# A change to a kernel

A Trainium2 kernel in raw Bass. Each change is traced through the code before it is run; then its result is given, and at the end why.

## The inputs

From the reference program:

~~~python
kernel_name = 'mk_gnn_resnorm_d4_gnn_r16_336a2b'
~~~

The reference program's inputs, by name, type and shape:

~~~text
x: float32 [6250, 64]
src: int32 [206250]
dst: int32 [206250]
edge_attr_64: float32 [206250, 64]
L0_gnn_W1: float32 [64, 64]
L0_gnn_b1: float32 [64]
L0_gnn_W2: float32 [64, 64]
L0_gnn_b2: float32 [64]
L1_gnn_We1: float32 [192, 128]
L1_gnn_be1: float32 [128]
L1_gnn_We2: float32 [128, 64]
L1_gnn_be2: float32 [64]
L1_gnn_Wn1: float32 [128, 128]
L1_gnn_bn1: float32 [128]
L1_gnn_Wn2: float32 [128, 64]
L1_gnn_bn2: float32 [64]
L2_gnn_W_key: float32 [64, 64]
L2_gnn_b_key: float32 [64]
L2_gnn_W_query: float32 [64, 64]
L2_gnn_b_query: float32 [64]
L2_gnn_W_value: float32 [64, 64]
L2_gnn_b_value: float32 [64]
L2_gnn_W_skip: float32 [64, 64]
L2_gnn_b_skip: float32 [64]
~~~

## The kernel

This version passes the check below. Parts that the changes do not touch are left out, as marked.

~~~python
import concourse.bass as bass
from concourse import mybir
from contextlib import ExitStack
N = 6250
E = 206250
D = 64
H = 128
P = 128
NB = -(-N // P)
NP = NB * P
FULL = N // NB
REST = N - FULL * NB
GROUP = 7
STEPS = NB // GROUP
EP = 125
# ... lines 16 to 21 stand in the diff
FT = WT // FCH
CH = 7
NC = NB // CH
# ... lines 25 to 29 left out
def build(nc, x, src, dst, feat, W1, b1, W2, b2, We1, be1, We2, be2, Wn1, bn1, Wn2, bn2,
# ... lines 31 to 40 left out
    with ctx:
# ... lines 42 to 57 left out
        def carve(kb, n, dt=f32, parts=P):
            a = int(kb * 256)
            size = {f32: 4, i32: 4, bf16: 2}[dt] * n
            b = a + -(-size // 4)
            assert b * 4 <= ARENA, (kb, n)
            v = arena[0:parts, a:b]
            return v if dt is f32 else v.bitcast(dt)[:, 0:n]
        XA = sb("XA", [P, NB, D + 2])
        XR = XA[:, :, 0:D]
# ... lines 67 to 70 left out
        SK = sb("SK", [P, NB, D])
# ... lines 72 to 94 left out
        isrc = carve(26, ET, i32, EP)
        idst = carve(33, ET, i32, EP)
        gcol = sb("gcol", [EP, 2], i32)
        scol = sb("scol", [EP, 1])
        slot = sb("slot", [EP, 1])
        sidx = sb("sidx", [EP, 1], i32)
        rowid = sb("rowid", [EP, 1])
        dup = sb("dup", [EP, 2])
        eq = sb("eq", [EP, EP])
        eqlow = sb("eqlow", [EP, EP])
        msg = sb("msg", [EP, H + 1])
        msg2 = sb("msg2", [EP, H])
        tot = sb("tot", [EP, H + 1])
        ft = sb("ft", [EP, D])
        ftT = sb("ftT", [D, EP])
# ... lines 110 to 114 left out
        ones_col = sb("ones_col", [P, 1])
        wcol = sb("wcol", [P, NB])
# ... lines 117 to 119 left out
        cnt = sb("cnt", [P, NB])
# ... lines 121 to 132 left out
        spare_room = SK[:, :, :].rearrange("p b f -> p (b f)")
        fwin = [spare_room[:, i * FT * D:(i + 1) * FT * D] for i in range(2)]
        sidx_w = spare_room[:, 2 * FT * D:2 * FT * D + NB * WT].bitcast(i32)
        srcw = carve(26, NB * WT, i32)
        dstw = carve(33, NB * WT, i32)
# ... lines 138 to 144 left out
        before = carve(87, NB * WT, bf16)
# ... lines 146 to 148 left out
        wpay = [carve(54 + 7 * i, 2 * NB * WT, bf16) for i in range(2)]
        fit = carve(44, GROUP * WT)
        srow = carve(45, GROUP * WT)
# ... lines 152 to 159 stand in the diff
        cs_c = [carve(68 + 2 * c, CH * P, bf16) for c in range(NC)]
        ptab = carve(76, NB * (D + 1))
        pres = carve(89, NB * (D + 1))
# ... lines 163 to 183 left out
        PS = ctx.enter_context(nc.psum_tensor("PS", [P, 8 * 512], f32))
        weights_in = sem("weights_in")
        edges_in = sem("edges_in")
        edges2_in = sem("edges2_in")
        x_in = sem("x_in")
        pool_const = sem("pool_const")
        dve_step = sem("dve_step")
        tab_ready = sem("tab_ready")
# ... lines 192 to 197 left out
        fold_kept = sem("fold_kept")
# ... lines 199 to 212 left out
        out_stored = sem("out_stored")
        const_ready = sem("const_ready")
        counted = sem("counted")
        start_made = sem("start_made")
        start_ready = sem("start_ready")
        window_in = sem("window_in")
        slot_step = sem("slot_step")
# ... lines 220 to 300 left out
        WEIGHTS = 16 * 25
# ... lines 302 to 320 left out
        TILES = {k: ET * sum(j < k for j in GENERAL) for k in range(7)}
        DONE = {k: sum(j < k for j in GENERAL) + 1 for k in range(7)}
        VSTEPS = {k: ET * sum(OWN_STEPS[j] for j in GENERAL if j < k) for k in range(7)}
        BY_DST = [True, False, True, False, True, True, False]
# ... lines 325 to 330 stand in the diff
            if c % 2:
                eng.wait_ge(cs_kept_v, w * (NC // 2) + (c // 2 + 1))
            else:
                eng.wait_ge(cs_kept, w * (NC - NC // 2) + (c // 2 + 1))
        def blocks(eng, body):
            body(0, 0, first=True)
            body(1, 1)
            body(2, 0)
            with eng.Fori(2, NB // 2 + 1) as i:
                body(i * 2 - 1, 1)
# ... lines 341 to 346 stand in the diff
                               (wpq[0:D, 0:H], We1[D:2 * D, :]), (wpq[0:D, H:2 * H], We1[2 * D:3 * D, :]),
                               (we2[:, :], We2), (wn1a[:, :], Wn1[0:D, :]), (wn2[:, :], Wn2),
                               (wkq[0:D, 0:D], Wk), (wkq[0:D, D:2 * D], Ws),
                               (wkq[0:D, 2 * D:3 * D], Wq), (wkq[0:D, 3 * D:4 * D], Wv)):
                    sp.dma_start(to, of).then_inc(weights_in, 16)
                    n += 16
                for to, of in ((w1x[D:D + 1, :], b1), (w2x[D:D + 1, :], b2), (wpq[D:D + 1, 0:H], be1),
                               (wkq[D:D + 1, 0:D], bk), (wkq[D:D + 1, D:2 * D], bs),
                               (wkq[D:D + 1, 2 * D:3 * D], bq), (wkq[D:D + 1, 3 * D:4 * D], bv)):
                    sp.dma_start(to, of.rearrange("(a n) -> a n", a=1)).then_inc(weights_in, 16)
                    n += 16
                sp.wait_ge(weights_clear, 3)
                sp.dma_start(wn1x[0:D, :], Wn1[D:2 * D, :]).then_inc(weights_in, 16)
                sp.dma_start(wn1x[D:D + 1, :], bn1.rearrange("(a n) -> a n", a=1)).then_inc(weights_in, 16)
                sp.dma_start(be2c[:, D + 1:D + 2], be2.rearrange("(n a) -> n a", a=1)).then_inc(weights_in, 16)
                n += 48
                for h in range(2):
                    sp.dma_start(wtwo[h * D:(h + 1) * D, :], We1[0:D, :]).then_inc(weights_in, 16)
                    n += 16
# ... lines 366 to 383 stand in the diff
                    .then_inc(filled[int(i > 0)], 16)
            sp.wait_ge(tab_ready, 1)
            sp.dma_start(nodes(tab[0]), TB).then_inc(tab_stored, 16)
# ... lines 387 to 389 left out
            def store_counts(w):
                for c in range(NC):
                    at = slice(c * CH * P, (c + 1) * CH * P)
                    sp.wait_ge(ct_kept, w * NC + (c + 1))
                    sp.dma_start(cnt_t[bass.ds(w, 1), :, at].rearrange("a p n -> p (a n)"), ct_c[c]).then_inc(cnt_stored[c], 16)
                    wait_cs(sp, w, c)
                    sp.dma_start(cnt_s[bass.ds(w, 1), :, at].rearrange("a p n -> p (a n)"), cs_c[c]).then_inc(cnt_stored[c], 16)
            with sp.Fori(0, NB) as w:
# ... lines 398 to 401 left out
            fast = sp.value_load(flag_i[0:1, 0:1], min_val=0, max_val=1)
            def product(k):
# ... lines 404 to 409 left out
                def load(w):
                    for c in range(NC):
                        if not isinstance(w, int) or w > 0 or n > 0:
                            sp.wait_ge(ring_used, w * NC + (n * NB * NC + c + 1 - NC))
                        sp.dma_start(cring[c], counts[bass.ds(w, 1), :, c * CH * P:(c + 1) * CH * P].rearrange("a p n -> p (a n)"))\
                            .then_inc(ring_in[c], 16)
                load(0)
                with sp.Fori(1, NB) as w:
# ... lines 418 to 425 left out
            def slots(k):
# ... lines 427 to 433 left out
                def load(w):
# ... lines 435 to 437 left out
                    for c in range(NC):
                        if not isinstance(w, int):
                            sp.wait_ge(pre_made, w * NC + (m * GB + c + 1 - NC))
                        for kk, to in ((0, selS[c]), (1, selT[c])):
                            row = slot_rows[bass.ds(w, 1), kk * NB + c * CH:kk * NB + (c + 1) * CH, :]
                            sp.dma_start(to, row.rearrange("a k s -> a (k s)").to_broadcast((P, CH * P))).then_inc(slot_in[c], 16)
                        if k == 4:
                            fs = feat_slot.rearrange("(w p b) f -> w p (b f)", w=NB, p=P)
                            sp.dma_start(fslot[c], fs[bass.ds(w, 1), :, c * CH * D:(c + 1) * CH * D].rearrange("a p n -> p (a n)"))\
                                .then_inc(slot_in[c], 16)
                def store(w):
                    sp.wait_ge(zb_kept, w + (m * NB + 1))
                    sp.dma_start(acc[k][bass.ds(w * P, P), :], ystage[:, 0:w_]).then_inc(y_stored, 16)
                load(0)
                with sp.Fori(1, NB) as w:
# ... lines 453 to 457 left out
            def general(k):
# ... lines 459 to 463 left out
                sp.dma_start(isrc, src.rearrange("(p t) -> p t", p=EP)).then_inc(edges2_in, 16)
                sp.dma_start(idst, dst.rearrange("(p t) -> p t", p=EP)).then_inc(edges2_in, 16)
                if k == 4:
                    ftv = feat.rearrange("(p t) f -> p t f", p=EP)
                    with sp.Fori(0, ET) as t:
                        sp.wait_ge(tile_done, t + (TILES[4] + DONE[4]))
                        sp.dma_start(ft[:, :], ftv[:, bass.ts(t, 1), :].rearrange("p a f -> p (a f)")).then_inc(ft_in, 16)
                sp.wait_ge(added[k], 16 * ET)
                sp.dma_start(AG[:, 0:NB * w], nodes(acc[k][0:NP, :])).then_inc(agg_in_general, 16)
            for k in range(7):
                w = W_TAB[k]
                if k > 0:
                    sp.wait_ge(tab_ready, k + 1)
# ... lines 477 to 490 left out
                        (slots if k in SLOT_PASSES else product)(k)
                    with sp.If(1 - fast):
                        general(k)
# ... lines 494 to 503 stand in the diff
            pool.wait_ge(weights_clear, 1)
            pool.memset(wpq[D:D + 1, H:2 * H], 0.0).then_inc(weights_clear, 1)
# ... lines 506 to 508 left out
            pool.memset(SK[:, :, :], 0.0).then_inc(pool_const, 1)
# ... lines 510 to 521 left out
            def general(k):
                w = W_TAB[k]
                pool.wait_ge(tab_stored, TAB_STORES[k])
                idx = lambda c: bass.IndirectOffsetOnAxis(ap=gcol[:, c:c + 1].bitcast(u32), axis=0)
                pool.wait_ge(zeroed, 16 * k + 16)
                pool.memset(mark[:, k:k + 1], 0.0).then_inc(tile_done, 1)
                with pool.Fori(0, ET) as t:
# ... lines 529 to 538 left out
                    pool.indirect_dma_start(acc[k], bass.IndirectOffsetOnAxis(ap=sidx[:, 0:1].bitcast(u32), axis=0),
                                            tot[:, 0:w], None, compute_op=ALU.add).then_inc(added[k], 16)
# ... lines 541 to 543 left out
            def last_parts():
                n = CH * W_TAB[5]
                def body(w, odd, first=False):
                    for c in range(NC):
                        i = (c + odd) % 2
                        pool.wait_ge(msg_mid, w * NC + (GB + c + 1))
                        pool.tensor_tensor(parts3[i][:, 2 * n:3 * n], hid[i][:, 0:n], parts3[i][:, n:2 * n], ALU.subtract)\
# ... lines 551 to 554 left out
            pool.memset(ones_col[:, :], 1.0).then_inc(const_ready, 1)
# ... lines 556 to 558 left out
            for to, step_, base in ((wcol, 1, 0), (wfirst, P, 0), (wrow, NP, -NB)):
                pool.iota(to[:, :], pattern=[[step_, NB]], base=base, channel_multiplier=0,
# ... lines 561 to 576 left out
            pool.affine_select(out=prefix3, in_=prefix3, compare_op=ALU.is_ge, fill=0.0,
                               base=-1, pattern=[[WT, RB], [1, WT]], channel_multiplier=-1).then_inc(const_ready, 1)
            pool.wait_ge(start_ready, 1)
            pool.iota(classes.rearrange("p (b t) -> p b t", b=NB), pattern=[[1, NB], [0, WT]], base=0, channel_multiplier=0,
                      allow_small_or_imprecise_dtypes=True).then_inc(const_ready, 1)
            pool.wait_ge(filled[0], 16)
            def fetch(w, c):
                h = c % 2
                first = pool.value_load(start_i[0:1, bass.ds(w, 1)], min_val=0, max_val=E - WE)
                if not isinstance(w, int) or w > 0 or c >= 2:
                    pool.wait_ge(feat_put[h], w * (FCH // 2 * FT * 16) + c // 2 * FT * 16)
                pool.dma_start(fwin[h].rearrange("p (t f) -> p t f", t=FT),
                               feat[bass.ds(first, WE), :].rearrange("(p t) f -> p t f", p=P)[:, c * FT:(c + 1) * FT, :])\
                    .then_inc(fwin_in[h], 16)
            def fetch_rows(w, odd):
# ... lines 592 to 595 left out
                pool.dma_start(sidx_p[odd][:, :], sidx_w[:, bass.ds(w * WT, WT)]).then_inc(sidx_kept, 16)
            def put_features(w, odd, more=True):
                for c in range(FCH):
# ... lines 599 to 603 left out
                    for t in range(FT):
                        n = c * FT + t
                        pool.indirect_dma_start(
                            feat_slot, bass.IndirectOffsetOnAxis(ap=sidx_p[odd][:, n:n + 1].bitcast(u32), axis=0),
# ... lines 608 to 619 left out
            with pool.Fori(1, 3) as i:
# ... lines 621 to 623 left out
            with pool.Fori(3, NB // 2) as i:
# ... lines 625 to 628 left out
            fast = pool.value_load(flag_i[0:1, 0:1], min_val=0, max_val=1)
# ... lines 630 to 633 left out
                with pool.If(1 - fast):
                    general(k)
        @block.tensor
# ... lines 637 to 643 stand in the diff
                nc.tensor.matmul(PS[:, 512:512 + H], we2T[:, :], wn1a[:, :], start=True, stop=True)
                nc.tensor.matmul(PS[0:D + 2, 1024:1024 + H], be2c[:, :], wn1a[:, :], start=True, stop=True).then_inc(fold_made, 1)
            def turn(name, i, src, wi):
                if i >= 2:
                    pe.wait_ge(xT_copied, turns_before[name] + i - 1)
                for j in range(GROUP):
                    at = i % 2 * 1024 + j * P
                    last = nc.tensor.transpose(PS[0:wi, at:at + P], src[:, i * GROUP + j, 0:wi], ident[:, :])
                last.then_inc(xT_made, 1)
            def linear(name, src, weight, wo, two=False):
                pe.wait_ge(lin_in, LIN.index(name) + 1)
                turn(name, 0, src, D + 1)
                for i in range(STEPS):
                    if i + 1 < STEPS:
                        turn(name, i + 1, src, D + 1)
# ... lines 659 to 716 left out
            def edge_pass(k):
                w = W_TAB[k]
                with pe.Fori(0, ET) as t:
                    pe.wait_ge(cols, t + (TILES[k] + 1))
                    nc.tensor.matmul(PS[0:EP, 0:EP], scol[:, 0:1].to_broadcast((EP, EP)), ident[0:EP, 0:EP],
                                     start=True, stop=True).then_inc(sT_made, 1)
                    if k == 4:
                        pe.wait_ge(ft_in, 16 * t + 16)
                        nc.tensor.matmul(PS[0:D, 1024:1024 + EP], ft[:, :], ident[0:EP, 0:EP], start=True, stop=True)\
                            .then_inc(ftT_made, 1)
                        pe.wait_ge(ftT_kept, t + 1)
                        nc.tensor.matmul(PS[0:EP, 1536:1536 + H], ftT[:, :], we1[:, 0, :], start=True, stop=True)\
                            .then_inc(fe_made, 1)
                    pe.wait_ge(eq_made, t + (TILES[k] + 1))
# ... lines 731 to 739 stand in the diff
                    if later(w, 0, 1):
                        pe.wait_ge(before_kept, w)
                    for i in range(4):
# ... lines 743 to 794 left out
                with pe.Fori(0, (NB - 3) // 2) as i:
# ... lines 796 to 800 left out
                nc.tensor.matmul(PS[0:1, 0:1], ones_col[:, :], placed1[:, :], start=True, stop=True).then_inc(total_made, 1)
            def make_counts():
                def body(w, odd, first=False):
                    for c in range(NC):
                        pe.wait_ge(hot_made, w * NC + (c + 1))
                        at = (c + odd) % 2 * 2048
                        if not first or c >= 2:
# ... lines 808 to 817 left out
            def product(k):
# ... lines 819 to 837 left out
                def by_source(w, first):
                    for c in range(NC):
                        pe.wait_ge(ring_in[c], 16 * w + 16 * (n * NB + 1))
                        for j in range(CH):
                            for s in range(3):
                                last = nc.tensor.matmul(PS[:, c * 512 + j * w_:c * 512 + (j + 1) * w_], cring[c][:, j * P:(j + 1) * P],
                                                        split[:, bass.ds(w * (3 * w_) + s * w_, w_)],
                                                        start=first and j == 0 and s == 0, stop=False, skip_group_check=True)
                        last.then_inc(ring_used, 1)
                if BY_DST[k]:
                    by_target(0)
                    with pe.Fori(1, NB) as w:
                        by_target(w)
                else:
                    by_source(0, True)
                    with pe.Fori(1, NB) as w:
                        by_source(w, False)
            def slots(k):
# ... lines 856 to 868 left out
                def meet(w, c, odd):
# ... lines 870 to 876 left out
                    for j in range(CH):
                        cut = slice(j * P, (j + 1) * P)
                        b = c * CH + j
                        to = at + (place_of[j] if k == 4 else j) * P
                        for s in range(3):
                            last = nc.tensor.matmul(PS[:, to:to + P], selS[c][:, cut],
                                                    qsplit[:, (b * 3 + s) * H:(b * 3 + s + 1) * H],
                                                    start=s == 0 and (k != 4 or j < 2), stop=False, skip_group_check=True)
                        for s in range(3):
                            last = nc.tensor.matmul(PS[:, to:to + w_], selT[c][:, cut],
                                                    dsplit[:, bass.ds(w * (3 * w_) + s * w_, w_)],
                                                    start=False, stop=k != 4 and s == 2, skip_group_check=True)
                    if k == 4:
                        for j in range(CH):
                            to = at + place_of[j] * P
                            rows = slice(half_of[j] * D, (half_of[j] + 1) * D)
                            last = nc.tensor.matmul(PS[:, to:to + P], fT[i][rows, pair_of[j] * P:(pair_of[j] + 1) * P],
# ... lines 894 to 907 left out
                def body(w, odd, first=False):
                    for c in range(NC):
                        transpose_features(w, c, odd)
                        for lag, part in ((2, meet), (4, add_up)):
                            if c >= lag:
                                part(w, c - lag, odd)
                            elif not first:
# ... lines 915 to 920 left out
                    add_up(NB - 1, c, 0)
            def fast_or_general(k):
                with pe.If(fast):
# ... lines 924 to 930 stand in the diff
            fast = pe.value_load(flag_i[0:1, 0:1], min_val=0, max_val=1)
            fast_or_general(0)
            fast_or_general(1)
# ... lines 934 to 944 left out
        def _(act):
# ... lines 946 to 951 left out
            def linear(name, to=None):
                copy_turned(name, 0, D + 1)
                for i in range(STEPS):
                    if i + 1 < STEPS:
                        copy_turned(name, i + 1, D + 1)
                    if to is None:
                        continue
                    for u in units_of_step(name, i):
# ... lines 960 to 963 left out
                        nc.scalar.activation(to[:, bs_[0]:bs_[-1] + 1, :], o, ACT.Copy).then_inc(lin_kept_q, 1)
# ... lines 965 to 976 left out
            def gates():
                with act.Fori(0, ET) as t:
                    act.wait_ge(gate_in, t + 1)
                    nc.scalar.activation(msg[:, 0:D], msg[:, 0:D], ACT.Sigmoid).then_inc(gate_out, 1)
            def place_edges():
# ... lines 982 to 997 left out
                def keep_rank(w, odd):
# ... lines 999 to 1001 left out
                    nc.scalar.activation(rank[:, bass.ds(w * WT, WT)], PS[:, 2560:2560 + WT], ACT.Copy)
# ... lines 1003 to 1005 left out
                def keep_slots(w):
# ... lines 1007 to 1010 left out
                    nc.scalar.activation(SD[:, bass.ds(w * (2 * NB), 2 * NB)], PS[:, 3072:3072 + 2 * NB], ACT.Copy)\
                        .then_inc(sd_kept, 1)
                def keep_rows(w):
                    act.wait_ge(rows_made, w + 1)
                    nc.scalar.activation(rowsT[:, bass.ds(w * P, P)], PS[0:2 * NB, 3584:3584 + P], ACT.Copy)\
# ... lines 1016 to 1029 left out
                with act.Fori(0, (NB - 3) // 2) as i:
# ... lines 1031 to 1034 left out
            def make_counts():
# ... lines 1036 to 1041 left out
                def body(w, odd, first=False, last=False):
                    for c in range(NC):
                        if c == 2 and not last:
                            repeat_slots(w + 1, 1 - odd)
                        if not first:
# ... lines 1047 to 1054 left out
                body(0, 0, first=True)
                body(1, 1)
                with act.Fori(1, NB // 2) as i:
# ... lines 1058 to 1060 left out
            def product(k):
# ... lines 1062 to 1067 left out
                with act.Fori(0, NC) as c:
                    at = bass.ds(c * CH, CH)
                    nc.scalar.activation(parts[:, at, 0, :], tabs[:, at, :], ACT.Copy).then_inc(hi_made, 1)
                with act.Fori(0, NC) as c:
                    at = bass.ds(c * CH, CH)
                    act.wait_ge(res_made, c + (n * NC + 1))
                    nc.scalar.activation(parts[:, at, 1, :], ress[:, at, :], ACT.Copy).then_inc(mid_made, 1)
                if BY_DST[k]:
# ... lines 1076 to 1082 left out
                    with act.Fori(1, NB) as w:
                        keep_first_part(w)
            def slots(k):
                m = SLOT_PASSES.index(k)
                w_ = W_TAB[k]
                for i, (tb, sp_, wd) in enumerate(((dtab, dsplit, w_), (qtab, qsplit, H))):
# ... lines 1089 to 1091 left out
                    with act.Fori(0, NC) as c:
                        nc.scalar.activation(s3[:, bass.ds(c * CH, CH), 0, :], t3[:, bass.ds(c * CH, CH), :], ACT.Copy)\
                            .then_inc(splits_hi, 1)
                    with act.Fori(0, NC) as c:
                        act.wait_ge(splits_res, c + (1 + NC * (2 * m + i)))
                        nc.scalar.activation(s3[:, bass.ds(c * CH, CH), 1, :], t3[:, bass.ds(c * CH, CH), :], ACT.Copy)\
# ... lines 1098 to 1129 left out
                def body(w, odd, first=False):
                    for c in range(NC):
# ... lines 1132 to 1134 left out
                        elif not first:
# ... lines 1136 to 1140 left out
            def fast_or_general(k):
                with act.If(fast):
                    (slots if k in SLOT_PASSES else product)(k)
# ... lines 1144 to 1149 stand in the diff
            fast = act.value_load(flag_i[0:1, 0:1], min_val=0, max_val=1)
            fast_or_general(0)
            fast_or_general(1)
# ... lines 1153 to 1169 left out
        def _(dve):
            done = [0]
            def step(ins):
                done[0] += 1
                ins.then_inc(dve_step, 1)
                dve.wait_ge(dve_step, done[0])
# ... lines 1176 to 1196 left out
            def fold_weights():
                dve.wait_ge(fold_made, 1)
                V.tensor_copy(we2T[:, :], PS[0:D, 0:H]).then_inc(fold_kept, 1)
                dve.wait_ge(fold_made, 2)
                V.tensor_copy(wfold[:, :], PS[:, 512:512 + H]).then_inc(fold_kept, 1)
                V.tensor_tensor(wn1x[:, :], wn1x[:, :], PS[0:D + 2, 1024:1024 + H], ALU.add).then_inc(fold_kept, 1)
# ... lines 1203 to 1206 left out
            def layer_norm(to=None):
                step(V.tensor_reduce(st[:, SUM, :], XR[:, :, :], AX.X, ALU.add))
                step(V.tensor_scalar(st[:, SUM, :], st[:, SUM, :], 1.0 / D, None, ALU.mult))
                step(V.tensor_tensor(XR[:, :, :], XR[:, :, :], per_node(SUM, D), ALU.subtract))
                step(V.tensor_tensor(NV[:, :, 0:D], XR[:, :, :], XR[:, :, :], ALU.mult))
                V.tensor_reduce(st[:, VAR, :], NV[:, :, 0:D], AX.X, ALU.add).then_inc(std_in, 1)
                root()
                step(V.reciprocal(st[:, TMP, :], st[:, TMP, :]))
                step(V.tensor_tensor(XR if to is None else to, XR[:, :, :], per_node(TMP, D), ALU.mult))
            def inverse(to, of):
                step(V.tensor_scalar(st[:, TMP, :], st[:, of, :], 1.0, None, ALU.max))
                step(V.reciprocal(st[:, TMP, :], st[:, TMP, :]))
                step(V.tensor_scalar(st[:, to, :], st[:, of, :], 0.0, None, ALU.is_gt))
                step(V.tensor_tensor(st[:, to, :], st[:, to, :], st[:, TMP, :], ALU.mult))
            def edge_pass(k):
                w = W_TAB[k]
                steps = OWN_STEPS[k]
                by = idst if BY_DST[k] else isrc
                dve.wait_ge(edges2_in, 32 * k + 32)
                with dve.Fori(0, ET) as t:
# ... lines 1227 to 1232 left out
                    V.tensor_copy(gcol[:, 0:1], idst[:, bass.ts(t, 1)])
                    V.tensor_copy(gcol[:, 1:2], isrc[:, bass.ts(t, 1)])
                    own(V.tensor_copy(scol[:, :], by[:, bass.ts(t, 1)]))
                    V.tensor_scalar(slot[:, :], scol[:, :], -1.0, rowid[:, :], ALU.mult, ALU.add).then_inc(cols, 1)
                    dve.wait_ge(sT_made, t + (TILES[k] + 1))
                    own(V.tensor_scalar(eq[:, :], PS[0:EP, 0:EP], scol[:, 0:1], None, ALU.is_equal))
                    own(V.tensor_tensor(eqlow[:, :], eq[:, :], lower[0:EP, 0:EP], ALU.mult))
                    own(V.tensor_reduce(dup[:, 0:1], eqlow[:, :], AX.X, ALU.max))
                    if k == 4:
                        dve.wait_ge(ftT_made, t + 1)
                        V.tensor_copy(ftT[:, :], PS[0:D, 1024:1024 + EP]).then_inc(ftT_kept, 1)
                        dve.wait_ge(gathered[k], 32 * t + 32)
                        own(V.tensor_tensor(msg[:, 0:H], msg[:, 0:H], msg2[:, :], ALU.add))
                        dve.wait_ge(fe_made, t + 1)
                        own(V.tensor_tensor(msg[:, 0:H], msg[:, 0:H], PS[0:EP, 1536:1536 + H], ALU.add))
                        own(V.tensor_scalar(msg[:, 0:H], msg[:, 0:H], 0.0, None, ALU.max))
                    elif k == 5:
                        dve.wait_ge(gathered[k], 32 * t + 32)
                        V.tensor_tensor(msg[:, 0:D], msg[:, 0:D], msg2[:, 0:D], ALU.add).then_inc(gate_in, 1)
                        dve.wait_ge(gate_out, t + 1)
                        own(V.tensor_tensor(msg[:, 0:D], msg[:, 0:D], msg2[:, D:H], ALU.mult))
                    else:
                        dve.wait_ge(gathered[k], 16 * t + 16)
                    V.scalar_tensor_tensor(sidx[:, :], dup[:, 0:1], slot[:, 0:1], scol[:, :], ALU.mult, ALU.add)\
                        .then_inc(eq_made, 1)
# ... lines 1258 to 1274 stand in the diff
                TS, STT, TT = V.tensor_scalar, V.scalar_tensor_tensor, V.tensor_tensor
                step(V.tensor_copy(t_f, srcw))
                step(TS(q_i, t_f, 1.0 / NB, None, ALU.mult))
                step(V.tensor_copy(q_f, q_i))
                step(STT(r_f, q_f, -float(NB), t_f, ALU.mult, ALU.add))
                step(TS(t_f, r_f, 0.0, None, ALU.is_lt))
                step(TT(q_f, q_f, t_f, ALU.subtract))
                step(STT(r_f, t_f, float(NB), r_f, ALU.mult, ALU.add))
                step(TS(t_f, r_f, float(NB), None, ALU.is_ge))
                step(TT(q_f, q_f, t_f, ALU.add))
                step(STT(r_f, t_f, -float(NB), r_f, ALU.mult, ALU.add))
                step(TS(pay[:, 0, :], q_f, 1.0, None, ALU.add))
                by_w = lambda a: a.rearrange("p (w t) -> p w t", w=NB)
                over = lambda a: a[:, :].rearrange("p (w a) -> p w a", a=1).to_broadcast((P, NB, WT))
                step(V.tensor_copy(t_f, dstw))
                step(TT(by_w(t_f), by_w(t_f), over(wfirst), ALU.subtract))
                step(TS(q_f, t_f, 0.0, None, ALU.is_ge))
                step(STT(q_f, t_f, float(P - 1), q_f, ALU.is_le, ALU.mult))
                step(TS(pay[:, 1, :], t_f, 1.0, None, ALU.add))
                step(STT(t_f, r_f, 1.0, q_f, ALU.add, ALU.mult))
                step(TS(class_b, t_f, -1.0, None, ALU.add))
                step(TT(by_w(r_f), by_w(r_f), over(wrow), ALU.add))
                def match_classes(w, odd):
# ... lines 1298 to 1300 left out
                    TT(ohx[odd].rearrange("p (b t) -> p b t", b=NB),
                       class_b[:, bass.ds(w * WT, WT)].rearrange("p (a t) -> p a t", a=1).to_broadcast((P, NB, WT)),
                       classes.rearrange("p (b t) -> p b t", b=NB), ALU.is_equal).then_inc(oh_made, 1)
                def pick_before(w, odd):
# ... lines 1305 to 1307 left out
                    for n, ins in enumerate((
                            lambda: TT(prod, before, ohx[odd], ALU.mult),
                            lambda: TT(prod[:, 0:24 * WT], prod[:, 0:24 * WT], prod[:, 24 * WT:48 * WT], ALU.add))):
                        ins().then_inc(slot_step, 1)
                        dve.wait_ge(slot_step, w * 2 + (NB + n + 1))
                    TT(prod[:, 0:12 * WT], prod[:, 0:12 * WT], prod[:, 12 * WT:24 * WT], ALU.add).then_inc(prod_made, 1)
# ... lines 1314 to 1321 left out
                def weigh(w, odd):
# ... lines 1323 to 1325 left out
                    for k in range(2):
                        last = TT(wpay[odd][:, k * NB * WT:(k + 1) * NB * WT].rearrange("p (b t) -> p b t", b=NB),
                                  ohx[odd].rearrange("p (b t) -> p b t", b=NB),
                                  pay[:, k, bass.ds(w * WT, WT)].rearrange("p (a t) -> p a t", a=1).to_broadcast((P, NB, WT)),
                                  ALU.mult)
                    last.then_inc(pay_made, 1)
                def put_rows(g):
# ... lines 1333 to 1337 left out
                    step(STT(fit, rank[:, at], float(SLOTS), fit, ALU.is_le, ALU.mult, accum_out=placed[:, g:g + 1]))
                    step(STT(srow, rank[:, at], float(NB), r_f[:, at], ALU.mult, ALU.add))
                    step(STT(srow, srow, spare[:, 0:1], fit, ALU.subtract, ALU.mult))
                    TS(sidx_w[:, at], srow, spare[:, 0:1], None, ALU.add).then_inc(srow_made, GROUP)
# ... lines 1342 to 1354 left out
                V.tensor_reduce(placed1[:, :], placed[:, :], AX.X, ALU.add).then_inc(placed_ready, 1)
                dve.wait_ge(total_made, 1)
                V.tensor_scalar(flag_i[:, :], PS[0:1, 0:1], float(E), None, ALU.is_equal).then_inc(flag_ready, 1)
            def make_counts():
                def one_hots(w, c, odd, first):
                    if not first:
# ... lines 1361 to 1363 left out
                    for k, to in ((0, ohs_c[c]), (1, oht_c[c])):
                        at = (k * NB + c * CH) * 4
                        last = V.tensor_tensor(
                            to.rearrange("p (b s a) -> p b s a", b=CH, a=4),
# ... lines 1368 to 1370 left out
                def keep(w, c, odd, first):
                    if c % 2 == 0:
                        return
                    if not first:
# ... lines 1375 to 1386 left out
            def product(k):
# ... lines 1388 to 1393 left out
                with dve.Fori(0, NC) as c:
                    at = bass.ds(c * CH, CH)
                    dve.wait_ge(hi_made, c + (n * NC + 1))
                    V.tensor_tensor(ress[:, at, :], tabs[:, at, :], parts[:, at, 0, :], ALU.subtract).then_inc(res_made, 1)
                with dve.Fori(0, NC) as c:
                    at = bass.ds(c * CH, CH)
                    dve.wait_ge(mid_made, c + (n * NC + 1))
                    V.tensor_tensor(parts[:, at, 2, :], ress[:, at, :], parts[:, at, 1, :], ALU.subtract).then_inc(split_made, 1)
                if BY_DST[k]:
                    m = sum(BY_DST[j] for j in PRODUCTS[:n])
                    with dve.Fori(0, NB) as w:
                        dve.wait_ge(ya_kept, w + (m * NB + 1))
                        dve.wait_ge(ring_used, w * NC + (n * NB * NC + NC))
                        V.tensor_tensor(ysum[:, bass.ds(w * w_, w_)], y0[:, 0:w_], PS[:, 512:512 + w_], ALU.add).then_inc(yb_kept, 1)
# ... lines 1408 to 1416 left out
            def slots(k):
                m = SLOT_PASSES.index(k)
                w_ = W_TAB[k]
                for i, (tb, sp_, wd) in enumerate(((dtab, dsplit, w_), (qtab, qsplit, H))):
                    t3 = tb[:, 0:NB * wd].rearrange("p (b f) -> p b f", b=NB)
                    s3 = sp_[:, 0:NB * 3 * wd].rearrange("p (b s f) -> p b s f", b=NB, s=3)
                    with dve.Fori(0, NC) as c:
                        at = bass.ds(c * CH, CH)
                        dve.wait_ge(splits_hi, c + (1 + NC * (2 * m + i)))
                        V.tensor_tensor(t3[:, at, :], t3[:, at, :], s3[:, at, 0, :], ALU.subtract).then_inc(splits_res, 1)
                    with dve.Fori(0, NC) as c:
                        at = bass.ds(c * CH, CH)
                        dve.wait_ge(splits_mid, c + (1 + NC * (2 * m + i)))
                        V.tensor_tensor(s3[:, at, 2, :], t3[:, at, :], s3[:, at, 1, :], ALU.subtract).then_inc(splits_lo, 1)
# ... lines 1431 to 1434 left out
                def select_sums(w, c):
                    if later(w, 0, 1):
                        dve.wait_ge(agg_made, w * NC + (m * GB + c + 1 - NC))
                    V.tensor_tensor(sumT[c].rearrange("p (b s) -> p b s", b=CH),
                                    SD[:, bass.ds(w * (2 * NB) + (NB + c * CH), CH)].rearrange("p (b a) -> p b a", a=1)
# ... lines 1440 to 1442 left out
                def gate(w, c, odd):
# ... lines 1444 to 1449 left out
                    V.tensor_tensor(h3, h3, pre3[:, :, D:H], ALU.mult).then_inc(pre_free, 1)
                def residual(w, c, odd):
                    i = (c + odd) % 2
                    dve.wait_ge(*((pre_free, w * NC + (c + 1)) if k == 4 else (msg_hi, w * NC + (c + 1))))
                    V.tensor_tensor(hid[i][:, 0:CH * w_], hid[i][:, 0:CH * w_], parts3[i][:, 0:CH * w_], ALU.subtract)\
                        .then_inc(msg_res, 1)
                def last_part(w, c, odd):
# ... lines 1457 to 1461 left out
                    V.tensor_tensor(parts3[i][:, 2 * n:3 * n], hid[i][:, 0:n], parts3[i][:, n:2 * n], ALU.subtract)\
                        .then_inc(msg_lo, 1)
                def second_part(w):
# ... lines 1465 to 1468 left out
                    V.tensor_tensor(ystage[:, 0:w_], y0[:, 0:w_], PS[:, 3584:3584 + w_], ALU.add).then_inc(zb_kept, 1)
                def body(w, odd, first=False):
                    for c in range(NC):
                        old = (w, c - 2, odd) if c >= 2 else None if first else (w - 1, NC + c - 2, 1 - odd)
# ... lines 1473 to 1480 left out
                        if c == 4 and not first:
# ... lines 1482 to 1493 left out
                    edge_pass(k)
                    dve.wait_ge(agg_in_general, 16 * k + 16)
            TB3 = TB.rearrange("p (b f) -> p b f", b=NB)
# ... lines 1497 to 1509 stand in the diff
            fast_or_general(0)
            step(V.tensor_copy(st[:, BDEG, :], sums(D + 1)[:, :, D:D + 1].rearrange("p b a -> p (b a)")))
            inverse(BINV, BDEG)
            dve.wait_ge(tab_stored, TAB_STORES[0])
            step(V.memset(TB3[:, :, D:D + 1], 1.0))
            V.tensor_tensor(TB3[:, :, 0:D], sums(D + 1)[:, :, 0:D], per_node(BINV, D), ALU.mult).then_inc(tab_ready, 1)
# ... lines 1516 to 1520 left out
            V.tensor_tensor(NW[:, :, 0:D], sums(D + 1)[:, :, 0:D], per_node(DINV, D), ALU.mult).then_inc(lin_in, 1)
            units("l0a", lambda at, o: V.tensor_scalar(NW[:, at, 0:D], o, 0.0, None, ALU.max))
            V.memset(vmark[:, :], 0.0).then_inc(tab_ready, 1)
            fast_or_general(2)
            V.tensor_tensor(NW[:, :, 0:D], sums(D), per_node(BINV, D), ALU.mult).then_inc(tab_ready, 1)
            fast_or_general(3)
            step(V.memset(NW[:, :, D:D + 1], 1.0))
            V.tensor_tensor(NW[:, :, 0:D], sums(D), per_node(DINV, D), ALU.mult).then_inc(lin_in, 1)
            units("l0b", lambda at, o: V.tensor_tensor(XR[:, at, :], XR[:, at, :], o, ALU.add))
# ... lines 1530 to 1533 left out
            V.memset(st[:, SUM, :], 0.0).then_inc(tab_ready, 1)
# ... lines 1535 to 1538 left out
            step(V.tensor_tensor(XR[:, :, :], XR[:, :, :], bn2b[:, :].rearrange("p (a f) -> p a f", a=1).to_broadcast((P, NB, D)),
                                 ALU.add))
            units("l1h", lambda at, o: V.tensor_tensor(XR[:, at, :], XR[:, at, :], o, ALU.add))
            layer_norm()
            V.memset(st[:, SUM, :], 0.0).then_inc(lin_in, 1)
            def keys_and_skips(at, o):
                V.tensor_copy(NW[:, at, 0:D], o[:, :, 0:D])
                return V.tensor_tensor(XR[:, at, :], XR[:, at, :], o[:, :, D:H], ALU.add)
            units("l2", keys_and_skips)
            dve.wait_ge(lin_kept_q, 2 * UNITS["l1pq"])
            V.memset(st[:, SUM, :], 0.0).then_inc(tab_ready, 1)
            fast_or_general(5)
            step(V.tensor_tensor(XR[:, :, :], XR[:, :, :], sums(D), ALU.add))
            layer_norm()
            step(V.tensor_scalar(st[:, DDEG, :], st[:, DDEG, :], 1.0, None, ALU.add))
            step(V.tensor_scalar(st[:, DINV, :], st[:, DDEG, :], DEG_EPS, None, ALU.add))
            step(V.reciprocal(st[:, DINV, :], st[:, DINV, :]))
            V.tensor_tensor(st[:, SUM, :], st[:, DDEG, :], st[:, DINV, :], ALU.mult).then_inc(std_in, 1)
            root()
            step(V.reciprocal(st[:, SCL, :], st[:, TMP, :]))
            step(V.tensor_tensor(SK[:, :, :], XR[:, :, :], per_node(SCL, D), ALU.mult))
            V.tensor_copy(NW[:, :, 0:D], SK[:, :, :]).then_inc(tab_ready, 1)
            step(V.tensor_tensor(st[:, SCL, :], st[:, SCL, :], st[:, DINV, :], ALU.mult))
            fast_or_general(6)
            step(V.tensor_tensor(SK[:, :, :], SK[:, :, :], sums(D), ALU.add))
            step(V.tensor_tensor(SK[:, :, :], SK[:, :, :], per_node(SCL, D), ALU.mult))
            step(V.tensor_tensor(XR[:, :, :], XR[:, :, :], SK[:, :, :], ALU.add))
            layer_norm(SK[:, :, :])
            V.memset(st[:, SUM, :], 0.0).then_inc(out_ready, 1)
_INS = ['x', 'src', 'dst', 'edge_attr_64', 'L0_gnn_W1', 'L0_gnn_b1', 'L0_gnn_W2', 'L0_gnn_b2',
# ... lines 1569 to 1589 left out
~~~

## The check

Each version is built for the chip and then run in the instruction-level simulator with its race detector on. The run must end, and the outputs must be finite and agree with the reference within bounds. A version can fail by a data race, a semaphore race, a deadlock, NaN or inf, wrong values, a read of memory that it has not written, or a refusal by the build. The simulator fills memory that was never written with NaN and refuses most reads of bytes that still belong to an earlier tile. The race detector takes semaphore waits and drains, with what follows from them, as order. Queue order serves between TensorE's matmuls and transposes, except in the row-tile case below; on another engine it does not order a compute instruction's write after an earlier compute instruction's read, whatever the distance. It also counts as data races, when nothing orders them, two engines on one PSUM bank and 32-partition quadrant, reads included; two matmuls from different row tiles of one tiling mode into one bank and quadrant; and two Pool instructions in which different Q7 cores both read or both write the same 16 partitions, the cores being counted from each operand's start partition. A wait on an engine's compute instruction covers its earlier compute instructions. Most reads of SBUF or PSUM bytes last written under another tensor's name are refused, padding included.

## Change 1, to the kernel above

~~~diff
--- before.py
+++ after.py
@@ -16,6 +16,9 @@
 ET = E // EP
 WT = 36
 WE = WT * P
+STRIDE = 10
+SAMPLES = ET // STRIDE
+EVEN = P - 16
 SLOTS = P
 FROWS = NB * NB * SLOTS
 FCH = 4
@@ -152,8 +155,8 @@
         rank = carve(134.5, NB * WT, bf16)
         rank4 = [carve(138 + i, WT * 4, bf16) for i in range(2)]
         rowsT = carve(114, NB * P, bf16, 2 * NB)
-        blk = carve(95, ET, bf16, EP)
-        prod_junk = carve(87, ET, bf16, EP)
+        blk = carve(57, SAMPLES, bf16, EP)
+        junk = carve(40, NB * SAMPLES, bf16, EP).rearrange("p (w n) -> p w n", w=NB)
         ohs_c = [carve(26 + 2 * c, CH * P, bf16) for c in range(NC)]
         oht_c = [carve(40 + 2 * c, CH * P, bf16) for c in range(NC)]
         ct_c = [carve(54 + 2 * c, CH * P, bf16) for c in range(NC)]
@@ -325,6 +328,12 @@
         nodes = lambda ap: ap.rearrange("(p b) f -> p (b f)", p=P)
         def later(w, c, n):
             return not isinstance(w, int) or w * NC + c >= n
+        def load_windows(eng, of, to):
+            eng.wait_ge(start_ready, 1)
+            for w in range(NB):
+                first = eng.value_load(start_i[0:1, w:w + 1], min_val=0, max_val=E - WE)
+                eng.dma_start(to[:, w * WT:(w + 1) * WT], of[bass.ds(first, WE)].rearrange("(p t) -> p t", p=P))\
+                    .then_inc(window_in, 16)
         def wait_cs(eng, w, c):
             if c < 0:
                 w, c = w - 1, c + NC
@@ -341,6 +350,9 @@
                 body(i * 2, 0)
         @block.sync
         def _(sp):
+            edges = dst.rearrange("(p t) -> p t", p=EP)
+            sp.dma_start(idst[0:EVEN, :], edges[0:EVEN, :]).then_inc(edges_in, 16)
+            sp.dma_start(idst[EVEN:EP, :], edges[EVEN:EP, :]).then_inc(edges_in, 16)
             n = 0
             with nc.allow_non_contiguous_dma(reason="small weights"):
                 for to, of in ((w1x[0:D, :], W1), (w2x[0:D, :], W2), (we1[:, :, :], We1.rearrange("(c d) h -> d c h", c=3)),
@@ -366,18 +378,12 @@
                 sp.dma_start(bn2b[:, :], bn2.rearrange("(a n) -> a n", a=1).to_broadcast((P, D))).then_inc(weights_in, 16)
                 n += 16
             assert n == WEIGHTS, n
-            sp.dma_start(idst[:, :], dst.rearrange("(p t) -> p t", p=EP)).then_inc(edges_in, 16)
             sp.wait_ge(pool_const, 2)
-            sp.dma_start(SK[0:FULL, :, :], x[0:FULL * NB, :].rearrange("(p b) f -> p b f", p=FULL)).then_inc(x_in, 16)
+            sp.dma_start(SK[0:EVEN, :, :], x[0:EVEN * NB, :].rearrange("(p b) f -> p b f", p=EVEN)).then_inc(x_in, 16)
+            sp.dma_start(SK[EVEN:FULL, :, :], x[EVEN * NB:FULL * NB, :].rearrange("(p b) f -> p b f", p=FULL - EVEN)).then_inc(x_in, 16)
             sp.dma_start(SK[FULL:FULL + 1, 0:REST, :],
                          x[FULL * NB:N, :].rearrange("(p b) f -> p b f", p=1)).then_inc(x_in, 16)
-            sp.wait_ge(start_ready, 1)
-            with sp.Fori(0, NB) as w:
-                first = sp.value_load(start_i[0:1, bass.ds(w, 1)], min_val=0, max_val=E - WE)
-                sp.dma_start(srcw[:, bass.ds(w * WT, WT)], src[bass.ds(first, WE)].rearrange("(p t) -> p t", p=P))\
-                    .then_inc(window_in, 16)
-                sp.dma_start(dstw[:, bass.ds(w * WT, WT)], dst[bass.ds(first, WE)].rearrange("(p t) -> p t", p=P))\
-                    .then_inc(window_in, 16)
+            load_windows(sp, src, srcw)
             for i in range(NC):
                 z = feat_slot[i * (FROWS // NC):(i + 1) * (FROWS // NC), :].rearrange("(p r) f -> p r f", p=P)
                 sp.dma_start(z, zero[:, 0:D].rearrange("p (a f) -> p a f", a=1).to_broadcast((P, FROWS // NC // P, D)))\
@@ -494,10 +500,12 @@
                 else:
                     general(k)
             sp.wait_ge(out_ready, 1)
-            sp.dma_start(out[0:FULL * NB, :].rearrange("(p b) f -> p b f", p=FULL), SK[0:FULL, :, :]).then_inc(out_stored, 16)
+            sp.dma_start(out[0:EVEN * NB, :].rearrange("(p b) f -> p b f", p=EVEN), SK[0:EVEN, :, :]).then_inc(out_stored, 16)
+            sp.dma_start(out[EVEN * NB:FULL * NB, :].rearrange("(p b) f -> p b f", p=FULL - EVEN),
+                         SK[EVEN:FULL, :, :]).then_inc(out_stored, 16)
             sp.dma_start(out[FULL * NB:N, :].rearrange("(p b) f -> p b f", p=1),
                          SK[FULL:FULL + 1, 0:REST, :]).then_inc(out_stored, 16)
-            sp.wait_ge(out_stored, 32)
+            sp.wait_ge(out_stored, 48)
         @block.gpsimd
         def _(pool):
             pool.memset(wn1x[:, :], 0.0).then_inc(weights_clear, 1)
@@ -637,7 +645,6 @@
         def _(pe):
             pe.wait_ge(pool_const, 10)
             pe.wait_ge(const_ready, 16)
-            pe.wait_ge(weights_in, WEIGHTS)
             def fold_weights():
                 nc.tensor.transpose(PS[0:D, 0:H], we2[:, :], ident[:, :]).then_inc(fold_made, 1)
                 pe.wait_ge(fold_kept, 1)
@@ -731,9 +738,6 @@
                     nc.tensor.matmul(PS[0:EP, 512:512 + w], eq[:, :], msg[:, 0:w], start=True, stop=True)\
                         .then_inc(tot_made, 1)
             def place_edges():
-                pe.wait_ge(counted, 1)
-                pe.wait_ge(fold_kept, 3)
-                nc.tensor.matmul(PS[0:1, 0:NB], ones_col[0:EP, :], cnt[0:EP, :], start=True, stop=True).then_inc(start_made, 1)
                 def count_before(w, odd):
                     o = ohx[odd]
                     pe.wait_ge(oh_made, w + 1)
@@ -924,7 +928,11 @@
                     (slots if k in SLOT_PASSES else product)(k)
                 with pe.If(1 - fast):
                     edge_pass(k)
+            pe.wait_ge(counted, 1)
+            nc.tensor.matmul(PS[0:1, 1536:1536 + NB], ones_col[0:EP, :], cnt[0:EP, :], start=True, stop=True).then_inc(start_made, 1)
+            pe.wait_ge(weights_in, WEIGHTS)
             fold_weights()
+            pe.wait_ge(fold_kept, 3)
             place_edges()
             make_counts()
             pe.wait_ge(flag_ready, 1)
@@ -1144,6 +1152,7 @@
                 if k == 5:
                     with act.If(1 - fast):
                         gates()
+            load_windows(act, dst, dstw)
             place_edges()
             make_counts()
             act.wait_ge(flag_ready, 1)
@@ -1258,17 +1267,19 @@
                     dve.wait_ge(tot_made, t + (TILES[k] + 1))
                     V.tensor_copy(tot[:, 0:w], PS[0:EP, 512:512 + w]).then_inc(tot_ready, 1)
             def count_blocks():
-                dve.wait_ge(edges_in, 16)
+                dve.wait_ge(edges_in, 32)
                 dve.wait_ge(const_ready, 16)
-                step(V.tensor_scalar(isrc, idst, 7, None, ALU.logical_shift_right))
-                step(V.tensor_copy(blk, isrc))
-                with dve.Fori(0, NB) as w:
-                    V.tensor_scalar(prod_junk, blk, wcol[0:EP, bass.ds(w, 1)], 0.0, ALU.is_lt, ALU.add,
-                                    accum_out=cnt[0:EP, bass.ds(w, 1)]).then_inc(slot_step, 1)
-                    dve.wait_ge(slot_step, w + 1)
+                step(V.tensor_scalar(isrc[:, 0:SAMPLES], idst.rearrange("p (n a) -> p n a", a=STRIDE)[:, :, 0], 7, None,
+                                     ALU.logical_shift_right))
+                step(V.tensor_copy(blk, isrc[:, 0:SAMPLES]))
+                for w in range(NB):
+                    last = V.tensor_scalar(junk[:, w, :], blk, wcol[0:EP, w:w + 1], 0.0, ALU.is_lt, ALU.add, accum_out=cnt[0:EP, w:w + 1])
+                    last.then_inc(slot_step, 1)
+                dve.wait_ge(slot_step, NB)
                 V.memset(vmark[:, :], 0.0).then_inc(counted, 1)
                 dve.wait_ge(start_made, 1)
-                V.tensor_scalar(start_i[:, :], PS[0:1, 0:NB], float(E - WE), None, ALU.min).then_inc(start_ready, 1)
+                step(V.tensor_scalar(cnt[0:1, :], PS[0:1, 1536:1536 + NB], float(STRIDE), float(STRIDE - 1), ALU.mult, ALU.subtract))
+                V.tensor_scalar(start_i[:, :], cnt[0:1, :], 0.0, float(E - WE), ALU.max, ALU.min).then_inc(start_ready, 1)
             def place_edges():
                 dve.wait_ge(const_ready, 17)
                 dve.wait_ge(window_in, 32 * NB)
@@ -1497,13 +1508,13 @@
             def sums(w):
                 return AG[:, 0:NB * w].rearrange("p (b f) -> p b f", b=NB)
             dve.wait_ge(pool_const, 10)
-            dve.wait_ge(x_in, 32)
+            count_blocks()
+            dve.wait_ge(x_in, 48)
             dve.wait_ge(weights_in, WEIGHTS)
             dve.wait_ge(tb_ones, 1)
             V.tensor_copy(TB3[:, :, 0:D], SK[:, :, :]).then_inc(tab_ready, 1)
             step(V.tensor_copy(XR[:, :, :], SK[:, :, :]))
             fold_weights()
-            count_blocks()
             place_edges()
             make_counts()
             fast = dve.value_load(flag_i[0:1, 0:1], min_val=0, max_val=1)
~~~

### Trace

1. Hunks in diff order.
   - Constants: STRIDE=10, SAMPLES=1650/10=165, EVEN=112.
   - `blk` moves to 57 KiB; `prod_junk` becomes `junk` at 40 KiB.
   - `load_windows` is a new helper: it waits `start_ready`, issues 49 DMAs and increments `window_in`.
   - SP loads `idst` first, in two DMAs. The x load and the out store become three DMAs each. SP keeps only the `srcw` windows.
   - PE moves the `weights_in` wait and moves the start matmul to PS columns 1536.. (bank 3).
   - ACT loads `dstw`.
   - `count_blocks` samples every tenth edge, unrolls its loop and rescales the sum.
   - DVE runs `count_blocks` before the `x_in` wait and both copies of `SK`.

2. Sizes. NB=49, FULL=127, REST=27, ET=1650, WT=36, WE=4608. `junk` holds 49*165=8085 bf16, 16170 bytes, so 40 to 55.8 KiB. `blk` takes 57 to 57.33. `idst` takes 33 to 39.45, `dstw` 33 to 39.9, `isrc` 26 to 32.45, `srcw` 26 to 32.9. None of the count's own buffers overlap each other. Whether some early Pool constant lies in 40 to 57 depends on left-out carve lines.

3. Do the split DMAs keep their totals? `edges_in` gets 2*16 and the wait is 32. `x_in` gets 48 and the wait is 48. `out_stored` gets 48 and the wait is 48. Rows 0:112, 112:127 and 127 cover x; rows 0:112 and 112:125 cover `idst`. Each printed wait needs the full total, so no partial completion can satisfy it.

4. `window_in`: SP gives 49*16=784, ACT the same, together 1568. DVE's `dve.wait_ge(window_in, 32 * NB)` is 1568. Only all 98 DMAs satisfy it, so two queues on one semaphore are harmless here.

5. Can ACT overwrite `idst` while DVE still reads it? DVE's shift reads `idst` inside `step`, which waits for completion, and `start_ready` is incremented much later. Both window loads begin with `eng.wait_ge(start_ready, 1)`. The `srcw` write over `isrc` follows the `blk` copy by the same chain. That wait closes both.

6. The unrolled count. Trip w=0 writes `junk[:,0,:]` and `cnt[:,0]`; w=24 and w=48 write their own rows and columns. There is no overlap, so no wait between the trips is needed, and the final `dve.wait_ge(slot_step, NB)` sees exactly 49 increments. The later waits for `w * 2 + (NB + n + 1)` in `pick_before` still start at 50, one past these 49. The `counted` memset follows that wait.

7. Values, if dst is sorted. Samples lie at global positions 0, 10, 20, since 1650 divides by 10. If S edges precede block w, the sample count is c=ceil(S/10), so 10c-9 lies between S-9 and S. The code computes c*10-9, then clamps to 0 and E-WE. At w=0 this is -9, clamped to 0. The start is never late and is early by at most nine, against an average block near 4224 in a window of 4608. Edges outside a block are masked in `place_edges`, and a missed edge makes `placed` differ from E, which selects the general path. The values hold.

8. PSUM and PE order. The matmul writes bank 3, quadrant 0. DVE reads it after `start_made`. Meanwhile PE runs `fold_weights` in banks 0, 1 and 2, so there is no collision. PE waits `fold_kept` 3 before `place_edges`, and DVE folds after its bank 3 read. The write to `cnt[0:1, :]` follows `start_made`, so PE has finished reading `cnt`. The `weights_in` wait still precedes the first weight read.

9. Can the early order deadlock? DVE needs `edges_in`, issued first on SP, and `const_ready` 16; PE needs the same constants. `start_ready` does not need x, so SP and ACT get past it on the printed lines. Left-out Pool lines before `const_ready` 16 are not visible.

10. What did `start_ready` imply before, and what does it imply now? Before, DVE ran `V.tensor_copy(TB3[:, :, 0:D], SK[:, :, :])` and `step(V.tensor_copy(XR[:, :, :], SK[:, :, :]))` ahead of `count_blocks`, so `start_ready` meant that `SK` had been loaded and read. Now `count_blocks()` stands before `dve.wait_ge(x_in, 48)`, so `start_ready` says nothing about `SK`.

11. Who writes `SK` after `start_ready`? `spare_room = SK[:, :, :].rearrange(...)` and `fwin` slices it. FT=9, so each window is 576 floats and the two cover floats 0 to 1151 of 3136, blocks 0 to 17 of `SK` on all partitions. Pool waits `start_ready`, makes `classes`, waits `filled[0]` at 16 and defines `fetch`, whose body is wholly printed. For w=0 and c=0 or 1 the guard `not isinstance(w, int) or w > 0 or c >= 2` is false, so it waits on nothing and issues the DMA into `fwin[h]`.

12. Does `filled[0]` restore the order? SP issues the x DMAs, then `load_windows`, then the fill that increments `filled[0]`. SP waits neither on `x_in` nor on DVE's copies between. The Trainium skill's DMA page says that DMAs through one engine are not ordered and that the completion semaphore is the order available. So `filled[0]` does not cover the DVE reads.

13. Could another wait precede the first fetch? `fetch_rows` copies `sidx_w`, written by DVE in `put_rows`, well after the `SK` copies; if its unseen wait ran before the first fetch, the order would hold. The first call sites are left out. The unguarded case for c=0 and 1 is the shape of a two-window prefetch issued ahead, and nothing printed puts it behind `fetch_rows`.

14. If the prefetch comes first, the first `fwin` write is unordered with both DVE reads. Wrong x values could follow on some schedules, but the race is met first. The unrolled `value_load` calls, 49 each on SP and ACT, carry a lesser build risk that the printed lines do not settle.

15. Weighing. Counts, sampled starts, bank 3 and window loads close. The moved `count_blocks` removes the only printed order between DVE's `SK` reads and Pool's `fwin` loads. The forecast is a data race on `SK`, with doubt left by the hidden call site.

Verdict before the run: it fails with a data race (chance of passing: 27 in 100).

### Result

The version failed with a data race.

~~~text
RaceCondition: Single-core race (core 0)
WRITE(SK) without proper synchronization with prior op READ(SK) which is DVE instruction #60, but this WRITE is only synchronized with DVE instructions through #58. The current op is SDMA packets on SWDGE queue 0 (qPoolDynamic) engines 0,1,2,3,4,5,6,7,8,9,10,11,12,13,14,15 (#0 on engine 0).
Prior Instruction I-15218 : DVE TensorCopy out=[dt.float32@XA_set:[[3234, 128], [66, 49], [1, 64]]] in=[dt.float32@SK_set:[[3136, 128], [1, 3136]]]  update:S[dve_step]++1
Current Instruction I-1712 :  PL DMACopy out=[dt.float32@SK_set:[[3136, 128], [1, 576]], R64[Pool_bcreg0_lo:Pool_bcreg0_hi]] in=[dt.float32@in_edge_attr_64_dram_set:R[Pool_tmp_1710][[2304, 128], [1, 576]], R64[Pool_bcreg0_lo:Pool_bcreg0_hi]] queue=qPoolDynamic mode=Copy oob_is_err=True cce_op=AluOpType.bypass single_packet=False ant_dge_precooked=False  update:S[fwin_in0]+=16
~~~

## Trying a fix

Steps 10 to 14 found this fault: I-1712, Pool's first 576-float `fwin` DMA, overwrites `SK` unordered with DVE #60, I-15218, the `XR` copy. Pool needs a wait covering both copies; `fold_kept` at 3 follows them and restores the former order without moving `count_blocks()` back.

~~~diff
--- before.py
+++ after.py
@@ -586,4 +586,5 @@
                                base=-1, pattern=[[WT, RB], [1, WT]], channel_multiplier=-1).then_inc(const_ready, 1)
             pool.wait_ge(start_ready, 1)
+            pool.wait_ge(fold_kept, 3)
             pool.iota(classes.rearrange("p (b t) -> p b t", b=NB), pattern=[[1, NB], [0, WT]], base=0, channel_multiplier=0,
                       allow_small_or_imprecise_dtypes=True).then_inc(const_ready, 1)
~~~

DVE waits for `x_in` at 48 and reads `SK` twice before `fold_weights`, so `fold_kept` at 3 orders Pool after the loads and both reads. PE already waits for the same count. DVE formerly folded before `start_ready`, so the new wait should close no cycle. Left-out arena users that relied on the late count, or on bytes now under `junk`, could still hide a second race. A pass is likely. Chance of passing: 83 in 100.

The patched version passed the check.

The run confirms that ordering Pool behind DVE's two copies removes the race; the patched version was not run on a chip. The patch cures the fault with more order than needed: `fold_kept` at 1 already follows the `XR` copy, and the wait could stand just before the first fetch. The first edge-feature loads must follow the x loads and both copies in any case; beyond that the patch also holds them behind the fold, and `classes` behind the x loads, the copies and the fold. The early count stays.

## Why change 1 failed

The deciding rule is the Trainium skill's: engines are ordered only through semaphores. In the passing kernel `count_blocks()` came after the copies out of `SK`, so `start_ready` covered them for Pool. A chip may put edge features into `XR`; timing could hide it (not run).

The trace in hindsight. The forecast was right. Steps 10 to 12 decided it: `start_ready` lost its meaning, `fwin` lies in `SK`, and `filled[0]` does not restore the order.

Step 7 is false in "is early by at most nine": the clamp to E-WE = 201642 can move a start further. At 33 edges per node the last block of 106 nodes starts near 202752, so its window is about 1110 early; it still reaches E, so no value suffers. Step 2's "57.33" should be 57.32, as `blk` takes 332 bytes.

Step 13 rested on left-out call sites; the message settles that the fetch is not behind the reads. The patched version settles the build doubt of step 14 and the hidden Pool lines of step 9 for the simulator.

To carry over. When a producer is moved ahead of other work on its engine, list each wait on its semaphore and check which earlier reads and writes that wait used to cover, above all where a buffer is reused under another view.
